# A change to a kernel

A Trainium2 kernel in raw Bass for eight cores. Each change is traced through the code before it is run; then its result is given, and at the end why.

## The inputs

From the reference program:

~~~python
kernel_name = 'mk_sandwich_d1_jaxref_1024_f8de48'
def setup_inputs(seed: int = 0):
    np.random.seed(seed)
    _w = jnp.asarray
    def _L0_attn_setup():
        import math
        import jax, jax.numpy as jnp
        import numpy as np
        NUM_HEAD = 16
        BLOCK_SIZE = 2048
        def get_slopes(n):
            def pow2(n):
                start = 2 ** (-2 ** (-(math.log2(n) - 3)))
                return [start * start ** i for i in range(n)]
            if math.log2(n).is_integer():
                return pow2(n)
            c = 2 ** math.floor(math.log2(n))
            return pow2(c) + get_slopes(2 * c)[0::2][:n - c]
        key = jax.random.key(seed)
        ks = jax.random.split(key, 5)
        B, T, C = (4, 2048, 1024)
        x = jax.random.normal(ks[0], (B, T, C), dtype=jnp.float32)
        Wq = 0.02 * jax.random.normal(ks[1], (C, C), dtype=jnp.float32)
        Wk = 0.02 * jax.random.normal(ks[2], (C, C), dtype=jnp.float32)
        Wv = 0.02 * jax.random.normal(ks[3], (C, C), dtype=jnp.float32)
        Wo = 0.02 * jax.random.normal(ks[4], (C, C), dtype=jnp.float32)
        return {'x': x, 'Wq': Wq, 'Wk': Wk, 'Wv': Wv, 'Wo': Wo}
    _L0_attn_in = _L0_attn_setup()
    def _L0_ffn_setup():
        import jax, jax.numpy as jnp
        import numpy as np
        E = 8
        TOP_K = 2
        LN_EPS = 1e-05
        def _layernorm(x, g, b):
            mu = jnp.mean(x, axis=-1, keepdims=True)
            var = jnp.var(x, axis=-1, keepdims=True)
            return (x - mu) * jax.lax.rsqrt(var + LN_EPS) * g + b
        key = jax.random.key(seed)
        ks = jax.random.split(key, 4)
        B, T, H, HF = (4, 2048, 1024, 2048)
        s_in = 1.0 / np.sqrt(H)
        s_hid = 1.0 / np.sqrt(HF)
        return {'x': jax.random.normal(ks[0], (B, T, H), dtype=jnp.float32), 'ln_g': jnp.ones((H,), dtype=jnp.float32), 'ln_b': jnp.zeros((H,), dtype=jnp.float32), 'rW': jax.random.normal(ks[1], (H, E), dtype=jnp.float32) * s_in, 'rb': jnp.zeros((E,), dtype=jnp.float32), 'W1': jax.random.normal(ks[2], (E, H, HF), dtype=jnp.float32) * s_in, 'b1': jnp.zeros((E, HF), dtype=jnp.float32), 'W2': jax.random.normal(ks[3], (E, HF, H), dtype=jnp.float32) * s_hid, 'b2': jnp.zeros((E, H), dtype=jnp.float32)}
    _L0_ffn_in = _L0_ffn_setup()
    _d = {
        "L0_attn_x": _L0_attn_in["x"],
        "L0_attn_Wq": _L0_attn_in["Wq"],
        "L0_attn_Wk": _L0_attn_in["Wk"],
        "L0_attn_Wv": _L0_attn_in["Wv"],
        "L0_attn_Wo": _L0_attn_in["Wo"],
        "L0_ffn_ln_g": _L0_ffn_in["ln_g"],
        "L0_ffn_ln_b": _L0_ffn_in["ln_b"],
        "L0_ffn_rW": _L0_ffn_in["rW"],
        "L0_ffn_rb": _L0_ffn_in["rb"],
        "L0_ffn_W1": _L0_ffn_in["W1"],
        "L0_ffn_b1": _L0_ffn_in["b1"],
        "L0_ffn_W2": _L0_ffn_in["W2"],
        "L0_ffn_b2": _L0_ffn_in["b2"],
    }
    _x0 = _d["L0_attn_x"]
    _d["L0_attn_x"] = jax.random.normal(jax.random.fold_in(jax.random.key(seed), 1), (8, 2048, 1024), dtype=_x0.dtype)
    del _x0
    return _d
~~~

## The kernel

This version passes the check below. Parts that the changes do not touch are left out, as marked.

~~~python
import math
import contextlib
import numpy as np
import concourse.bass as bass
import concourse.mybir as mybir
from concourse.bass_utils import run_bass_kernel_spmd
F32 = mybir.dt.float32
BF16 = mybir.dt.bfloat16
I32 = mybir.dt.int32
AF = mybir.ActivationFunctionType
ALU = mybir.AluOpType
AX = mybir.AxisListType.X
C = 1024
NH = 16
E = 8
HF = 2048
EPS = 1e-5
T = 2048
NC4 = 4
NPL = 23
BSZ = 256
TABR = 7 * 2048 + NPL * BSZ
SPARE = 256
KB = 1024
GRP = []
_f = 0
for _c in range(NC4):
    for _p in range(8):
        GRP.append((_c, _p, _f, 4 * _c + 4))
        _f += 4 * _c + 4
NST = _f
NIT = NST + 2
NG = len(GRP)
STEP = [(g, kb) for g in range(NG) for kb in range(GRP[g][3])]
SUBW = [128, 256] + [512] * 6
PLN = 3
def _slopes(n):
    start = 2 ** (-(2 ** (-(math.log2(n) - 3))))
    return [start * start ** i for i in range(n)]
def _mask_counts():
    cnt, n = {}, 0
    for s, (g, kb) in enumerate(STEP):
        if kb >= 4 * GRP[g][0]:
            n += 1
            cnt[s] = n
    return cnt
class Plan:
    def __init__(self):
# ... lines 49 to 59 left out
        for g in range(NG):
            c, p, f, kn = GRP[g]
            b = f + 2
            nc, np_ = (c, p + 1) if p < 7 else (c + 1, 0)
# ... lines 64 to 71 left out
                parts += [(k, i, npart) for i in range(npart)]
            m = len(its)
            for j, it in enumerate(its):
                lo, hi = -(-j * len(parts) // m), -(-(j + 1) * len(parts) // m)
                mine = parts[lo:hi]
                if lo == len(parts) or parts[lo][1] == 0:
                    self.special(it, due)
                for (k, i, npart) in mine:
                    if i == 0:
                        self.add(k)
                    self.at[it].append((self.num[k], i, npart))
                    if i == npart - 1:
                        self.end[it].append(self.num[k])
                        if k[0] == "O" and k[2] == 1:
                            o = k[1]
                            for nm, dl in (("sa", 1), ("r1", 3), ("x1", 4), ("sx", 5), ("r2", 7), ("u", 8), ("z", 9)):
                                self.pos[nm].setdefault(it + dl, []).append(o)
                            due.append([it + 11, ("Z", o)])
                        if k[0] == "X" and k[1] >= 5:
                            t = k[1]
                            for nm, dl in (("lns", -5), ("lnr", -3), ("lnz", -2)):
                                self.pos[nm].setdefault(max(it + dl, 0), []).append(t)
        assert not due, due
    def add(self, k):
        self.num[k] = len(self.unit)
        self.unit.append(k)
    def whole(self, it, k):
        self.add(k)
        npart = 4 if k[0] in "QKVO" else 1
        for i in range(npart):
            self.at[it].append((self.num[k], i, npart))
        self.end[it].append(self.num[k])
    def special(self, it, due):
        for d in sorted(due):
            if d[0] <= it:
                due.remove(d)
                kind, o = d[1]
                self.whole(it, d[1])
                if kind == "Z":
                    due.append([it + 3, ("R", o)])
                if kind == "R":
                    self.pos["e2"].setdefault(it + 2, []).append(o)
                    due.append([it + 3, ("P", o)])
                return
    def spread(self, c, p):
        o0 = 4 * (c - 1)
        t0 = 4 * (c + 1)
        if c == 0:
            return {0: [("V", t, 1) for t in range(4)] + [("X", 4)], 1: [("X", 5), ("V", 4, 0)],
                    2: [("X", 6), ("V", 4, 1)], 3: [("X", 7), ("V", 5, 0)], 4: [("V", 5, 1), ("V", 6, 0)],
                    5: [("V", 6, 1)], 6: [("V", 7, 0)], 7: [("V", 7, 1)]}[p]
        if c < 3:
            return {0: [("X", t0)],
                    1: [("X", t0 + 1), ("O", o0, 0), ("O", o0, 1)],
                    2: [("X", t0 + 2), ("V", t0, 0), ("V", t0, 1)],
                    3: [("X", t0 + 3), ("O", o0 + 1, 0), ("O", o0 + 1, 1)],
                    4: [("V", t0 + 1, 0), ("V", t0 + 1, 1), ("V", t0 + 2, 0)],
                    5: [("O", o0 + 2, 0), ("O", o0 + 2, 1), ("V", t0 + 2, 1)],
                    6: [("V", t0 + 3, 0), ("V", t0 + 3, 1)],
                    7: [("O", o0 + 3, 0), ("O", o0 + 3, 1)]}[p]
        if p in (1, 2, 4, 5):
            i = {1: 0, 2: 1, 4: 2, 5: 3}[p]
            return [("O", o0 + i, 0), ("O", o0 + i, 1)]
        return []
def build_core_program():
    nc = bass.Bass("TRN2", target_bir_lowering=False)
    def din(name, shape, dt):
        return nc.dram_tensor(name, shape, dt, kind="ExternalInput").ap()
    def dscr(name, shape, dt):
        return nc.dram_tensor(name, shape, dt, kind="Internal").ap()
    x_in = din("x", [T, C], F32)
    wq_in = din("wq", [128, 8, 1024], F32)
    wk_in = din("wk", [128, 8, 1024], F32)
    wv_in = din("wv", [128, 8, 1024], F32)
    wo_in = din("wo", [128, 8, 1024], F32)
    w1_in = din("w1", [E * 4 * 128, 4096], F32)
    w2_in = din("w2", [E * 4 * 128, 4096], F32)
    b1_in = din("b1h", [E * 128, 16], F32)
    b2_in = din("b2h", [E, C], F32)
    rw_in = din("rw", [128, 64], F32)
    cst_in = din("cst", [128, 96], F32)
    bfc_in = din("bfc", [128, 384], BF16)
    f_in = din("fac", [128, 1024], BF16)
    tab0_in = din("tab0", [TABR, 2], F32)
    z0_in = din("z0", [SPARE, C], BF16)
    y_out = nc.dram_tensor("y", [T, C], F32, kind="ExternalOutput").ap()
    x1d = dscr("x1d", [T, C], F32)
    accd = dscr("accd", [T + SPARE, C], F32)
    zd = dscr("zd", [T + SPARE, C], BF16)
    tab = dscr("tab", [TABR, 2], F32)
    tab4 = tab.rearrange("(r two) c -> r (two c)", two=2)
    pl = Plan()
    U = pl.unit
    N = pl.num
    MK = _mask_counts()
    slope = _slopes(NH)
    BLK = [p // 2 + (12 if p % 2 else 0) for p in range(NPL)]
    es = contextlib.ExitStack()
    with es:
        arena = es.enter_context(nc.sbuf_tensor("arena", [128, 208 * KB - 256], mybir.dt.uint8))
        base = nc.lookup_mloc(arena).addr
        def vt(name, shape, dt, off):
            return nc.alloc_sbuf_tensor_at(name, shape, dt, offset=base + off)
        WQ = vt("WQ", [128, 8192], BF16, 0)
        WK = vt("WK", [128, 8192], BF16, 16 * KB)
        WV = vt("WV", [128, 8192], BF16, 32 * KB)
        z1T = [vt("z1Ta", [128, 4096], BF16, 48 * KB), vt("z1Tb", [128, 4096], BF16, 56 * KB)]
        kT = vt("kT", [128, 16384], BF16, 64 * KB)
        VS = vt("VS", [128, 16384], BF16, 96 * KB)
        FS = vt("FS", [128, 1024], BF16, 128 * KB)
        WO = vt("WO", [128, 8192], BF16, 132 * KB)
        aT = [vt("aTa", [128, 4096], BF16, 148 * KB), vt("aTb", [128, 4096], BF16, 156 * KB)]
        slab = [vt("slab%d" % i, [128, 1024], BF16, (164 + 2 * i) * KB) for i in range(4)]
        qT = [vt("qTa", [128, 512], BF16, 172 * KB), vt("qTb", [128, 512], BF16, 173 * KB)]
        stg = vt("stg", [128, 512], F32, 174 * KB)
        den = vt("den", [128, 512], F32, 176 * KB)
        zTr = vt("zTr", [128, 1024], BF16, 178 * KB)
        xr = vt("xr", [128, 1024], F32, 180 * KB)
        z1s = vt("z1s", [128, 1024], BF16, 184 * KB)
        at_ = [vt("at0", [128, 1024], F32, 186 * KB), vt("at1", [128, 1024], F32, 190 * KB)]
        xt_ = [vt("xt0", [128, 1024], F32, 194 * KB), vt("xt1", [128, 1024], F32, 198 * KB)]
        zt = vt("zt", [128, 1024], BF16, 202 * KB)
        CB = 204 * KB
        cst = vt("cstS", [128, 96], F32, CB)
        bfc = vt("bfcS", [128, 384], BF16, CB + 384)
        rwg = vt("rwg", [128, 64], BF16, CB + 1152)
        rwb = vt("rwb", [128, 64], BF16, CB + 1280)
        rbc = vt("rbc", [128, 8], F32, CB + 1408)
        rwf = vt("rwf", [128, 64], F32, CB + 1440)
        st1 = vt("st1", [128, 32], F32, CB + 1696)
        stO = vt("stO", [128, 64], F32, CB + 1824)
        rsc = vt("rsc", [128, 128], F32, CB + 2080)
        mrun = vt("mrun", [128, 8], BF16, CB + 2592)
        mcur = vt("mcur", [128, 32], BF16, CB + 2624)
        epsv = vt("epsv", [128, 2], F32, CB + 2688)
        posi = vt("posi", [128, 4], I32, CB + 2720)
        dat = vt("dat", [128, 8], F32, CB + 2752)
        xh = [vt("xh%d" % i, [128, 1024], F32, (148 + 4 * i) * KB) for i in range(4)]
        z1h = [vt("z1h%d" % i, [128, 1024], BF16, (132 + 2 * i) * KB) for i in range(5)]
        ta = [vt("ta%d" % i, [128, 1024], F32, (64 + 4 * i) * KB) for i in range(4)]
        tx = [vt("tx%d" % i, [128, 1024], F32, (80 + 4 * i) * KB) for i in range(4)]
        tz = [vt("tz%d" % i, [128, 1024], BF16, (96 + 2 * i) * KB) for i in range(4)]
        tzT = [vt("tzT%d" % i, [128, 1024], BF16, (104 + 2 * i) * KB) for i in range(4)]
        tst = vt("tst", [128, 128], F32, 112 * KB)
        trs = vt("trs", [128, 512], F32, 113 * KB)
        tpos = vt("tpos", [128, 8], I32, 115 * KB)
        tdat = vt("tdat", [128, 16], F32, 115 * KB + 64)
        xsc = vt("xsc", [128, 1024], F32, 116 * KB)
        W1s = [vt("W1a", [128, 16384], BF16, 0), vt("W1b", [128, 16384], BF16, 64 * KB)]
        W2s = [vt("W2a", [128, 16384], BF16, 32 * KB), vt("W2b", [128, 16384], BF16, 96 * KB)]
        yb = [vt("yb%d" % i, [128, 2048], F32, (132 + 8 * i) * KB) for i in range(2)]
        hT = vt("hT", [128, 4096], BF16, 148 * KB)
        b2s = [vt("b2a", [128, 1024], F32, 156 * KB), vt("b2b", [128, 1024], F32, 160 * KB)]
        zg = [vt("zg%d" % i, [128, 2048], BF16, (164 + 4 * i) * KB) for i in range(3)]
        zT = [vt("zTa", [128, 2048], BF16, 176 * KB), vt("zTb", [128, 2048], BF16, 180 * KB)]
        b1s = [vt("b1s%d" % i, [128, 16], F32, 186 * KB + 64 * i) for i in range(3)]
        lst = [vt("lst%d" % i, [128, 4], F32, 187 * KB + 32 * i) for i in range(6)]
        toki = [vt("toki%d" % i, [128, 2], I32, 188 * KB + 32 * i) for i in range(6)]
        idx = vt("idx", [128, 7 * NPL], I32, 189 * KB)
        fst = vt("fst", [128, 16 * 20], F32, 190 * KB)
        x1f = vt("x1f", [128, 16384], F32, 64 * KB)
        accf = vt("accf", [128, 16384], F32, 0)
        ident = bfc[:, 0:128]
        ones = bfc[:, 128:256]
        cmask = bfc[:, 256:384]
        rev = cst[:, 0:8]
        kcst = cst[:, 8:16]
        bidx = cst[:, 16:16 + NPL]
        pcol = cst[:, 40:41]
        gcol = cst[:, 41:49]
        bcol = cst[:, 49:57]
        rbrow = cst[:, 57:65]
        tokf = cst[:, 65:81]
        PB = [es.enter_context(nc.psum_tensor("pb%d" % i, [128, 512], F32)) for i in range(8)]
        def pbf(i):
            return PB[i][:, :].bitcast(BF16)
        def ap(t, off, dims):
            a = t if isinstance(t, bass.AP) else t[:, :]
            return bass.AP(tensor=a.tensor, offset=a.offset + off, ap=[a.ap[0]] + dims)
        def sem(name):
            return es.enter_context(nc.semaphore(name))
        s_c, s_c2, s_small = sem("s_c"), sem("s_c2"), sem("s_small")
        s_init = sem("s_init")
        s_xh = [sem("s_xh%d" % i) for i in range(4)]
        s_x, s_st, s_rq, s_z1 = sem("s_x"), sem("s_st"), sem("s_rq"), sem("s_z1")
        s_wq, s_wk = [sem("s_wq%d" % i) for i in range(8)], [sem("s_wk%d" % i) for i in range(8)]
        s_wv, s_wo = [sem("s_wv0"), sem("s_wv1")], sem("s_wo")
        s_fu = sem("s_fu")
        s_f = [sem("s_f0"), sem("s_f1")]
        s_sc, s_ex, s_mk, s_pv = sem("s_sc"), sem("s_ex"), sem("s_mk"), sem("s_pv")
        s_dn, s_nm, s_rc, s_at = sem("s_dn"), sem("s_nm"), sem("s_rc"), sem("s_at")
        s_sa, s_r1, s_x1, s_sx, s_r2, s_u, s_z = (sem("s_sa"), sem("s_r1"), sem("s_x1"), sem("s_sx"), sem("s_r2"),
                                                  sem("s_u"), sem("s_z"))
        s_x0, s_x1s, s_us, s_zs = sem("s_x0"), sem("s_x1s"), sem("s_us"), sem("s_zs")
        s_m, s_d, s_e2, s_ps = sem("s_m"), sem("s_d"), sem("s_e2"), sem("s_ps")
        s_tab, s_ttab = [sem("s_tab0"), sem("s_tab1")], sem("s_ttab")
        s_dd = sem("s_dd")
        s_tx0 = [sem("s_tx0%d" % i) for i in range(4)]
        s_to, s_tsa, s_ta, s_tx, s_tsx, s_tr2, s_tu, s_tz_ = (sem("s_to"), sem("s_tsa"), sem("s_ta"), sem("s_tx"),
                                                             sem("s_tsx"), sem("s_tr2"), sem("s_tu"), sem("s_tz"))
        s_tzt, s_tze, s_trt, s_tlg, s_tm, s_td, s_te2, s_tp, s_tps = (
            sem("s_tzt"), sem("s_tze"), sem("s_trt"), sem("s_tlg"), sem("s_tm"), sem("s_td"), sem("s_te2"),
            sem("s_tp"), sem("s_tps"))
        s_idx = sem("s_idx")
        s_wf = [[sem("s_wf%d_%d" % (h, q)) for q in range(8)] for h in range(2)]
        s_ls = [sem("s_ls%d" % i) for i in range(6)]
        s_li = sem("s_li")
        s_zg = [sem("s_zg%d" % i) for i in range(3)]
        s_b1 = [sem("s_b1%d" % i) for i in range(3)]
        s_b2 = [sem("s_b20"), sem("s_b21")]
        s_t, s_te, s_h, s_ge, s_m2, s_ye, s_y, s_ad = (sem("s_t"), sem("s_te"), sem("s_h"), sem("s_ge"), sem("s_m2"),
                                                       sem("s_ye"), sem("s_y"), sem("s_ad"))
        s_x1l = [sem("s_x1l%d" % i) for i in range(4)]
        s_al = [sem("s_al%d" % i) for i in range(8)]
        s_fs, s_fr, s_fo, s_yo = sem("s_fs"), sem("s_fr"), sem("s_fo"), sem("s_yo")
        def evacuated(e, n):
            e.wait_ge(s_f[n % 2], n // 2 + 1)
        def off0(s):
            g, kb = STEP[s]
            return max(0, kb - 4 * GRP[g][0]) * 128
        block = es.enter_context(nc.Block())
        @block.sync
        def _(e):
            e.dma_start(out=xh[0][:, :], in_=x_in[0:128, :]).then_inc(s_xh[0], 16)
            e.dma_start(out=cst[:, :], in_=cst_in).then_inc(s_c, 16)
            e.dma_start(out=bfc[:, :], in_=bfc_in).then_inc(s_c, 16)
            for t in range(1, 4):
                e.dma_start(out=xh[t][:, :], in_=x_in[t * 128:(t + 1) * 128, :]).then_inc(s_xh[t], 16)
            e.dma_start(out=FS[:, :], in_=f_in).then_inc(s_c2, 16)
            e.dma_start(out=rwf[:, :], in_=rw_in).then_inc(s_c2, 16)
            e.dma_start(out=xr[:, :], in_=x_in[512:640, :]).then_inc(s_x, 16)
            e.dma_start(out=tab, in_=tab0_in).then_inc(s_dd, 16)
            e.dma_start(out=zd[T:T + SPARE, :], in_=z0_in).then_inc(s_dd, 16)
            e.dma_start(out=accd[T:T + SPARE, :], in_=x_in[0:SPARE, :]).then_inc(s_dd, 16)
            for it in range(NIT + 6):
                for t in pl.pos["lns"].get(it + 4, []) if it else \
                        [t for k in range(5) for t in pl.pos["lns"].get(k, [])]:
                    e.wait_ge(s_z1, t)
                    e.dma_start(out=xr[:, :], in_=x_in[t * 128:(t + 1) * 128, :]).then_inc(s_x, 16)
                for o in pl.pos["sa"].get(it, []):
                    if o >= 2:
                        e.wait_ge(s_x1s, 16 * (o - 1))
                        e.wait_ge(s_u, o - 1)
                    e.dma_start(out=xt_[o % 2][:, :], in_=x_in[o * 128:(o + 1) * 128, :]).then_inc(s_x0, 16)
                for o in pl.pos["x1"].get(it - 1, []):
                    e.wait_ge(s_x1, o + 1)
                    e.dma_start(out=x1d[o * 128:(o + 1) * 128, :], in_=xt_[o % 2][:, :]).then_inc(s_x1s, 16)
                    e.wait_ge(s_x1s, 16 * (o + 1))
                for o in pl.pos["z"].get(it - 1, []):
                    e.wait_ge(s_u, o + 1)
                    e.dma_start(out=accd[o * 128:(o + 1) * 128, :], in_=at_[o % 2][:, :]).then_inc(s_us, 16)
                    e.wait_ge(s_z, o + 1)
                    e.dma_start(out=zd[o * 128:(o + 1) * 128, :], in_=zt[:, :]).then_inc(s_zs, 16)
                    e.wait_ge(s_us, 16 * (o + 1))
                    e.wait_ge(s_zs, 16 * (o + 1))
            e.wait_ge(s_sc, 2 * NST)
            for i in range(4):
                e.dma_start(out=tx[i][:, :], in_=x_in[(12 + i) * 128:(13 + i) * 128, :]).then_inc(s_tx0[i], 16)
            for i in range(4):
                o = 12 + i
                e.wait_ge(s_tx, i + 1)
                e.dma_start(out=x1d[o * 128:(o + 1) * 128, :], in_=tx[i][:, :]).then_inc(s_x1s, 16)
                e.wait_ge(s_tz_, i + 1)
                e.dma_start(out=zd[o * 128:(o + 1) * 128, :], in_=tz[i][:, :]).then_inc(s_zs, 16)
                e.wait_ge(s_tu, i + 1)
                e.dma_start(out=accd[o * 128:(o + 1) * 128, :], in_=ta[i][:, :]).then_inc(s_us, 16)
            e.wait_ge(s_x1s, 16 * 16)
            e.wait_ge(s_m2, 16 * 22)
            for k in range(4):
                e.dma_start(out=x1f[:, k * 4096:(k + 1) * 4096].rearrange("p (t c) -> p t c", t=4),
                            in_=x1d[k * 512:(k + 1) * 512, :].rearrange("(t p) c -> p t c", p=128)
                            ).then_inc(s_x1l[k], 16)
            e.wait_ge(s_m2, 16 * 23)
            e.wait_ge(s_ad, 32 * NPL)
            for k in range(8):
                e.dma_start(out=accf[:, k * 2048:(k + 1) * 2048].rearrange("p (t c) -> p t c", t=2),
                            in_=accd[k * 256:(k + 1) * 256, :].rearrange("(t p) c -> p t c", p=128)
                            ).then_inc(s_al[k], 16)
            for t in range(16):
                e.wait_ge(s_fo, t + 1)
                e.dma_start(out=y_out[t * 128:(t + 1) * 128, :], in_=accf[:, t * 1024:(t + 1) * 1024]
                            ).then_inc(s_yo, 16)
            e.wait_ge(s_yo, 16 * 16)
        @block.gpsimd
        def _(e):
            def wqk(dc):
                e.dma_start(out=WQ[:, dc * 1024:(dc + 1) * 1024], in_=wq_in[:, dc, :]).then_inc(s_wq[dc], 16)
                e.dma_start(out=WK[:, dc * 1024:(dc + 1) * 1024], in_=wk_in[:, dc, :]).then_inc(s_wk[dc], 16)
            last_w = e.to_reg(E * 512 - 1)
            last_b2 = e.to_reg(E - 1)
            wqk(0)
            for half in range(2):
                e.dma_start(out=WV[:, :].rearrange("p (cc d) -> p cc d", cc=8)[:, :, half * 512:(half + 1) * 512],
                            in_=wv_in[:, :, half * 512:(half + 1) * 512]).then_inc(s_wv[half], 16)
                if half == 0:
                    wqk(1)
            for dc in range(2, 8):
                wqk(dc)
            for it in range(NIT + 6):
                if it == 10:
                    e.wait_ge(s_fu, N[("X", 4)] + 1)
                    e.dma_start(out=WO[:, :], in_=wo_in.rearrange("p cc d -> p (cc d)")).then_inc(s_wo, 16)
                for n in pl.end[it - 1] if 1 <= it <= NIT else []:
                    if U[n][0] == "P":
                        o = U[n][1]
                        if o == 0:
                            e.wait_ge(s_dd, 48)
                        e.wait_ge(s_ps, o + 1)
                        for k in range(2):
                            e.indirect_dma_start(
                                out=tab, out_offset=bass.IndirectOffsetOnAxis(
                                    posi[:, (o % 2) * 2 + k:(o % 2) * 2 + k + 1], 0),
                                in_=dat[:, (o % 2) * 4 + 2 * k:(o % 2) * 4 + 2 * k + 2], in_offset=None
                            ).then_inc(s_tab[o % 2], 16)
            e.wait_ge(s_fu, N[("K", 3, 7)] + 1)
            for q in range(4):
                e.dma_start(out=W1s[0][:, q * 4096:(q + 1) * 4096], in_=w1_in[q * 128:(q + 1) * 128, :]
                            ).then_inc(s_wf[0][q], 16)
            for q in range(4):
                e.dma_start(out=W2s[0][:, q * 4096:(q + 1) * 4096], in_=w2_in[q * 128:(q + 1) * 128, :]
                            ).then_inc(s_wf[0][4 + q], 16)
            e.wait_ge(s_tps, 1)
            for i in range(4):
                for k in range(2):
                    e.indirect_dma_start(
                        out=tab, out_offset=bass.IndirectOffsetOnAxis(tpos[:, k * 4 + i:k * 4 + i + 1], 0),
                        in_=tdat[:, (i * 2 + k) * 2:(i * 2 + k) * 2 + 2], in_offset=None).then_inc(s_ttab, 16)
            def list_gather(p):
                e.indirect_dma_start(out=lst[p % 6][:, :], out_offset=None, in_=tab4,
                                     in_offset=bass.IndirectOffsetOnAxis(idx[:, p:p + 1], 0)).then_inc(s_ls[p % 6], 16)
            def z_gather(p):
                e.wait_ge(s_li, p + 1)
                if p >= 3:
                    e.wait_ge(s_t, 2 * (p - 2))
                for i in range(2):
                    e.indirect_dma_start(out=zg[p % 3][:, i * 1024:(i + 1) * 1024], out_offset=None, in_=zd,
                                         in_offset=bass.IndirectOffsetOnAxis(toki[p % 6][:, i:i + 1], 0)).then_inc(s_zg[p % 3], 16)
            def b1_gather(p):
                if p >= 3:
                    e.wait_ge(s_ge, 16 * (p - 2))
                e.indirect_dma_start(out=b1s[p % 3][:, :], out_offset=None, in_=b1_in,
                                     in_offset=bass.IndirectOffsetOnAxis(idx[:, 6 * NPL + p:6 * NPL + p + 1], 0)).then_inc(s_b1[p % 3], 16)
            def b2_gather(p):
                if p >= 2:
                    e.wait_ge(s_y, p - 1)
                e.indirect_dma_start(out=b2s[p % 2][:, :], out_offset=None, in_=b2_in,
                                     in_offset=bass.IndirectOffsetOnAxis(idx[:, 5 * NPL + p:5 * NPL + p + 1], 0),
                                     bounds_check=last_b2, oob_is_err=False).then_inc(s_b2[p % 2], 16)
            def w_gather(p, q):
                h = p % 2
                if p >= 2:
                    if q < 4:
                        e.wait_ge(s_h, 16 * (p - 2) + 4 * (q + 1))
                    else:
                        e.wait_ge(s_m2, 16 * (p - 2) + 4 * (q - 3))
                src = w1_in if q < 4 else w2_in
                col = (1 + q % 4) * NPL + p
                dst = W1s[h] if q < 4 else W2s[h]
                e.indirect_dma_start(out=dst[:, (q % 4) * 4096:(q % 4 + 1) * 4096], out_offset=None, in_=src,
                                     in_offset=bass.IndirectOffsetOnAxis(idx[:, col:col + 1], 0),
                                     bounds_check=last_w, oob_is_err=False).then_inc(s_wf[h][q], 16)
            def y_scatter(p):
                e.wait_ge(s_y, p + 1)
                if p >= 1:
                    e.wait_ge(s_ad, 32 * p)
                for i in range(2):
                    e.indirect_dma_start(out=accd, out_offset=bass.IndirectOffsetOnAxis(toki[p % 6][:, i:i + 1], 0),
                                         in_=yb[p % 2][:, i * 1024:(i + 1) * 1024], in_offset=None,
                                         compute_op=ALU.add).then_inc(s_ad, 16)
            e.wait_ge(s_idx, 1)
            e.wait_ge(s_tab[0], 32 * 6)
            e.wait_ge(s_tab[1], 32 * 6)
            e.wait_ge(s_ttab, 16 * 8)
            for p in range(3):
                list_gather(p)
            e.wait_ge(s_zs, 16 * 16)
            z_gather(0)
            b1_gather(0)
            b2_gather(0)
            z_gather(1)
            e.wait_ge(s_us, 16 * 16)
            e.wait_ge(s_x1s, 16 * 16)
            for q in range(8):
                w_gather(1, q)
            b1_gather(1)
            b2_gather(1)
            for p in range(NPL + 1):
                if p + 3 < NPL:
                    if p >= 3:
                        e.wait_ge(s_y, p - 2)
                    list_gather(p + 3)
                if p + 2 < NPL:
                    z_gather(p + 2)
                    b1_gather(p + 2)
                if p >= 1:
                    y_scatter(p - 1)
                    if p + 1 < NPL:
                        b2_gather(p + 1)
                if p + 2 < NPL:
                    for q in range(8):
                        w_gather(p + 2, q)
            e.wait_ge(s_ad, 32 * NPL)
        @block.tensor
        def _(e):
            def unit_part(n, i, npart):
                k = U[n]
                kind = k[0]
                bk = 6 + n % 2
                if i == 0:
                    e.wait_ge(s_f[n % 2], n // 2)
                lo, hi = 8 * i // npart, 8 * (i + 1) // npart
                if kind == "X":
                    t = k[1]
                    e.wait_ge(s_z1, t + 1)
                    src = z1h[t] if t < 5 else z1s
                    for cc in range(8):
                        r = e.transpose(pbf(bk)[:, cc * 128:(cc + 1) * 128], src[:, cc * 128:(cc + 1) * 128], ident)
                elif kind in "QK":
                    c, dc = k[1], k[2]
                    W = WQ if kind == "Q" else WK
                    if i == 0:
                        e.wait_ge((s_wq if kind == "Q" else s_wk)[dc], 16)
                        for t in range(4 * c, 4 * c + 4):
                            evacuated(e, N[("X", t)])
                    for cc in range(lo, hi):
                        r = e.matmul(PB[bk][:, :], W[:, dc * 1024 + cc * 128:dc * 1024 + cc * 128 + 128],
                                     z1T[c % 2][:, cc * 512:(cc + 1) * 512], start=(cc == 0), stop=(cc == 7))
                elif kind == "V":
                    t, half = k[1], k[2]
                    c, j = t // 4, t % 4
                    if i == 0:
                        e.wait_ge(s_wv[half], 16)
                        evacuated(e, N[("X", t)])
                    for cc in range(lo, hi):
                        r = e.matmul(PB[bk][:, :], z1T[c % 2][:, cc * 512 + j * 128:cc * 512 + j * 128 + 128],
                                     WV[:, cc * 1024 + half * 512:cc * 1024 + half * 512 + 512],
                                     start=(cc == 0), stop=(cc == 7))
                elif kind == "O":
                    o, half = k[1], k[2]
                    c, j = o // 4, o % 4
                    if i == 0:
                        e.wait_ge(s_wo, 16)
                        e.wait_ge(s_at, 8 * (c + 1))
                    for cc in range(lo, hi):
                        r = e.matmul(PB[bk][:, :], aT[c % 2][:, cc * 512 + j * 128:cc * 512 + j * 128 + 128],
                                     WO[:, cc * 1024 + half * 512:cc * 1024 + half * 512 + 512],
                                     start=(cc == 0), stop=(cc == 7))
                elif kind == "Z":
                    o = k[1]
                    e.wait_ge(s_z, o + 1)
                    for cc in range(8):
                        r = e.transpose(pbf(bk)[:, cc * 128:(cc + 1) * 128], zt[:, cc * 128:(cc + 1) * 128], ident)
                elif kind == "R":
                    o = k[1]
                    evacuated(e, N[("Z", o)])
                    for cc in range(8):
                        r = e.matmul(PB[bk][:, 0:8], zTr[:, cc * 128:(cc + 1) * 128], rwg[:, cc * 8:cc * 8 + 8],
                                     start=(cc == 0), stop=(cc == 7))
                elif kind == "P":
                    o = k[1]
                    e.wait_ge(s_m, o + 1)
# ... lines 533 to 538 left out
                if i == npart - 1:
                    r.then_inc(s_fu, 1)
            def scores(s):
                g, kb = STEP[s]
                c, p, f, kn = GRP[g]
                q0 = off0(s)
                if kb == 0:
                    evacuated(e, N[("Q", c, p)])
                    evacuated(e, N[("K", c, p)])
                for hp in range(2):
# ... lines 549 to 551 left out
                    e.matmul(PB[2 * (s % 2) + hp][:, q0:512],
                             kT[r0:r0 + 64, p * 2048 + kb * 128:p * 2048 + kb * 128 + 128],
                             qT[g % 2][r0:r0 + 64, q0:512], start=True, stop=True,
                             tile_position=(r0, 0)).then_inc(s_sc, 1)
            def weighted(s):
                g, kb = STEP[s]
                c, p, f, kn = GRP[g]
                q0 = off0(s)
                if kb == 0 and g >= 1:
# ... lines 561 to 589 left out
            for it in range(NIT):
                if it < NST:
                    scores(it)
                for (n, i, npart) in pl.at[it]:
# ... lines 594 to 598 left out
            def out_part(i, lo, hi):
                for cc in range(lo, hi):
                    for half in range(2):
                        r = e.matmul(PB[tbk[i][half]][:, :], aT[1][:, cc * 512 + i * 128:cc * 512 + i * 128 + 128],
                                     WO[:, cc * 1024 + half * 512:cc * 1024 + half * 512 + 512],
                                     start=(cc == 0), stop=(cc == 7))
                return r
            e.wait_ge(s_ex, 2 * NST)
            e.wait_ge(s_at, 31)
            out_part(0, 0, 7)
# ... lines 609 to 645 left out
            def turn(p):
                e.wait_ge(s_zg[p % 3], 32 * (p // 3 + 1))
                for k in range(2):
                    if p >= 1:
                        e.wait_ge(s_te, 2 * (p - 1) + k + 1)
                    for j in range(4):
                        for i in range(2):
                            cc = 4 * k + j
                            r = e.transpose(pbf(6 + k)[:, j * 256 + i * 128:j * 256 + i * 128 + 128],
                                            zg[p % 3][:, i * 1024 + cc * 128:i * 1024 + cc * 128 + 128], ident)
                    r.then_inc(s_t, 1)
            e.wait_ge(s_tps, 1)
            turn(0)
            for p in range(NPL):
                h = p % 2
                e.wait_ge(s_te, 2 * (p + 1))
                for fc in range(16):
                    if fc % 4 == 0:
                        e.wait_ge(s_wf[h][fc // 4], 16 * (p // 2 + 1))
                    if 16 * p + fc >= 2:
                        e.wait_ge(s_ge, 16 * p + fc - 1)
                    for cc in range(8):
                        w0 = (fc // 4) * 4096 + cc * 512 + (fc % 4) * 128
                        r = e.matmul(PB[4 + fc % 2][:, 0:256], W1s[h][:, w0:w0 + 128],
                                     zT[h][:, cc * 256:(cc + 1) * 256], start=(cc == 0), stop=(cc == 7))
                    r.then_inc(s_h, 1)
# ... lines 672 to 675 left out
                for fc in range(16):
                    e.wait_ge(s_ge, 16 * p + fc + 1)
                    if fc % 4 == 0:
                        e.wait_ge(s_wf[h][4 + fc // 4], 16 * (p // 2 + 1))
                    for i in range(2):
                        for hs in range(2):
                            r = e.matmul(PB[2 * i + hs][:, :], hT[:, fc * 256 + i * 128:fc * 256 + i * 128 + 128],
                                         W2s[h][:, fc * 1024 + hs * 512:fc * 1024 + hs * 512 + 512],
                                         start=(fc == 0), stop=(fc == 15))
                    r.then_inc(s_m2, 1)
        @block.scalar
        def _(e):
            def rs(st, v, o):
                e.activation(st[:, o:o + 1], st[:, v:v + 1], AF.Ln, bias=epsv[:, 0:1], scale=1.0)
                e.drain()
                return e.activation(st[:, o + 1:o + 2], st[:, o:o + 1], AF.Exp, bias=0.0, scale=-0.5)
            def rs2(st, v, o):
                e.activation(st[:, o:o + 1], st[:, v:v + 1], AF.Ln, bias=epsv[:, 0:1], scale=1.0)
                e.drain()
                e.activation(st[:, o + 1:o + 2], st[:, o:o + 1], AF.Exp, bias=0.0, scale=-0.5)
                e.activation(st[:, o + 2:o + 3], st[:, o:o + 1], AF.Exp, bias=0.0, scale=-1.0)
                e.drain()
                e.activation(st[:, o + 3:o + 4], st[:, o + 2:o + 3], AF.Ln, bias=epsv[:, 1:2], scale=-EPS)
                e.drain()
                return e.activation(st[:, o + 4:o + 5], st[:, o + 3:o + 4], AF.Exp, bias=0.0, scale=-0.5)
            def ln_r(t):
                sp = st1[:, (t % 2) * 16:(t % 2) * 16 + 16]
                e.wait_ge(s_st, t + 1)
                rs(sp, 13, 14).then_inc(s_rq, 1)
# ... lines 705 to 707 left out
            for it in range(NIT + 20):
                if it < NST:
                    g, kb = STEP[it]
                    c, p, f, kn = GRP[g]
                    q0 = off0(it)
                    w = SUBW[p]
                    for hp in range(2):
                        h = 2 * p + hp
                        e.wait_ge(s_sc, 2 * it + hp + 1)
                        if it >= 4:
                            e.wait_ge(s_pv, it - 3)
# ... lines 719 to 724 left out
                for g in range(NG):
                    c, p, f, kn = GRP[g]
                    if f + kn + 1 == it:
                        e.wait_ge(s_pv, f + kn)
# ... lines 729 to 735 left out
                for n in pl.end[it] if it < NIT else []:
                    if U[n][0] == "O":
                        o, half = U[n][1], U[n][2]
                        e.wait_ge(s_fu, n + 1)
                        if o >= 2 and half == 0:
                            e.wait_ge(s_us, 16 * (o - 1))
                            e.wait_ge(s_z, o - 1)
                        e.copy(at_[o % 2][:, half * 512:(half + 1) * 512], PB[6 + n % 2][:, :]
                               ).then_inc(s_f[n % 2], 1)
                for t in pl.pos["lnr"].get(it, []):
# ... lines 746 to 756 left out
            def norm_in(i):
                st = tst[:, i * 32:i * 32 + 32]
                e.wait_ge(s_tsa, i + 1)
                rs(st, 13, 14)
                e.activation(st[:, 24:25], st[:, 12:13], AF.Copy, bias=0.0, scale=-1.0)
                e.drain()
                e.activation(st[:, 25:26], st[:, 24:25], AF.Copy, bias=0.0, scale=st[:, 15:16])
                e.drain()
                for half in range(2):
                    r = e.activation(ta[i][:, half * 512:(half + 1) * 512], PB[tbk[i][half]][:, :], AF.Identity,
                                     bias=st[:, 25:26], scale=st[:, 15:16])
                r.then_inc(s_ta, 1)
            def second(i):
                st = tst[:, i * 32:i * 32 + 32]
                e.wait_ge(s_tsx, i + 1)
                rs2(st, 17, 18).then_inc(s_tr2, 1)
            def evac_z(i):
                e.wait_ge(s_tzt, i + 1)
                e.copy(tzT[i][:, :], pbf(tbk[i][0])).then_inc(s_tze, 1)
# ... lines 776 to 805 left out
        def _(e):
            def stats(st, so, do, b0, b1):
                e.bn_stats(st[:, so:so + 6], b0)
                e.bn_stats(st[:, so + 6:so + 12], b1)
                e.drain()
                return e.bn_aggr(st[:, do:do + 2], st[:, so:so + 12])
            def halves(b):
                return b[:, 0:512], b[:, 512:1024]
            def ln_s(t):
                sp = st1[:, (t % 2) * 16:(t % 2) * 16 + 16]
                xb = xh[t] if t < 4 else xr
                if t < 4:
                    e.wait_ge(s_xh[t], 16)
                else:
                    e.wait_ge(s_x, 16 * (t - 3))
                if t >= 2:
                    e.wait_ge(s_z1, t - 1)
                stats(sp, 0, 12, *halves(xb)).then_inc(s_st, 1)
            def ln_z(t):
                sp = st1[:, (t % 2) * 16:(t % 2) * 16 + 16]
                xb = xh[t] if t < 4 else xr
                zb = z1h[t] if t < 5 else z1s
                e.wait_ge(s_rq, t + 1)
                if t >= 6:
                    e.wait_ge(s_fu, N[("X", t - 1)] + 1)
                e.tensor_scalar(zb[:, :], xb[:, :], sp[:, 12:13], sp[:, 15:16], ALU.subtract, ALU.mult
                                ).then_inc(s_z1, 1)
            def top2(q, nt, logits, bc_rb, rel):
                def b3(off):
                    return ap(q, off, [[8, nt], [1, 8]])
                def col(off):
                    return ap(q, off, [[1, nt]])
                def spread(off):
                    return ap(q, off, [[1, nt], [0, 8]])
# ... lines 840 to 865 left out
            def picks(q, nt, tok, dt_):
                s = 48 * nt
                e.tensor_scalar(ap(q, s + 14 * nt, [[1, nt]]), ap(q, s + 13 * nt, [[1, nt]]), 1.0, None, ALU.add)
                e.drain()
                e.reciprocal(ap(q, s + 15 * nt, [[1, nt]]), ap(q, s + 14 * nt, [[1, nt]]))
                e.drain()
                e.tensor_copy(ap(dt_, 1, [[4, nt]]), ap(q, s + 15 * nt, [[1, nt]]))
                e.tensor_tensor(ap(dt_, 3, [[4, nt]]), ap(q, s + 15 * nt, [[1, nt]]), ap(q, s + 13 * nt, [[1, nt]]),
                                ALU.mult)
                e.tensor_copy(ap(dt_, 0, [[4, nt], [2, 2]]), ap(tok, 0, [[1, nt], [0, 2]]))
            def rows(q, nt, ranks, rel, pos):
                s = 48 * nt
                for k in range(2):
                    r = e.tensor_tensor(ap(q, (32 + 8 * k) * nt, [[8, nt], [1, 8]]), ranks,
                                        ap(q, (16 + 8 * k) * nt, [[8, nt], [1, 8]]), ALU.mult)
                if rel is not None:
                    r.then_inc(rel, 1)
                e.drain()
                e.reduce_sum(ap(q, s + 6 * nt, [[1, 2 * nt]]), ap(q, 32 * nt, [[8, 2 * nt], [1, 8]]), axis=AX)
                e.drain()
                return e.tensor_tensor(pos, ap(q, s + 6 * nt, [[1, 2 * nt]]), ap(q, s + 8 * nt, [[1, 2 * nt]]), ALU.add)
            def evac(n):
                k = U[n]
                kind = k[0]
                bk = 6 + n % 2
                e.wait_ge(s_fu, n + 1)
                if kind == "X":
                    t = k[1]
# ... lines 894 to 950 left out
            for it in range(NIT + 20):
# ... lines 952 to 959 left out
                for g in range(NG):
                    c, p, f, kn = GRP[g]
                    if f + kn + 1 == it:
                        e.wait_ge(s_pv, f + kn)
# ... lines 964 to 969 left out
                for o in pl.pos["sa"].get(it, []):
                    evacuated(e, N[("O", o, 0)])
                    evacuated(e, N[("O", o, 1)])
                    if o >= 2:
                        e.wait_ge(s_r2, o - 1)
                    stats(stO[:, (o % 2) * 32:(o % 2) * 32 + 32], 0, 12, *halves(at_[o % 2])).then_inc(s_sa, 1)
                for o in pl.pos["x1"].get(it, []):
                    st = stO[:, (o % 2) * 32:(o % 2) * 32 + 32]
                    e.wait_ge(s_r1, o + 1)
                    e.wait_ge(s_x0, 16 * (o + 1))
                    e.tensor_scalar(at_[o % 2][:, :], at_[o % 2][:, :], st[:, 12:13], st[:, 15:16],
                                    ALU.subtract, ALU.mult)
                    e.drain()
                    e.tensor_tensor(xt_[o % 2][:, :], at_[o % 2][:, :], xt_[o % 2][:, :], ALU.add).then_inc(s_x1, 1)
                    e.drain()
                for o in pl.pos["sx"].get(it, []):
                    stats(stO[:, (o % 2) * 32:(o % 2) * 32 + 32], 0, 16, *halves(xt_[o % 2])).then_inc(s_sx, 1)
                for o in pl.pos["u"].get(it, []):
                    st = stO[:, (o % 2) * 32:(o % 2) * 32 + 32]
                    e.wait_ge(s_r2, o + 1)
                    e.tensor_scalar(at_[o % 2][:, :], xt_[o % 2][:, :], st[:, 16:17], st[:, 19:20],
                                    ALU.subtract, ALU.mult).then_inc(s_u, 1)
                    e.drain()
                for o in pl.pos["z"].get(it, []):
                    st = stO[:, (o % 2) * 32:(o % 2) * 32 + 32]
                    if o >= 1:
                        e.wait_ge(s_fu, N[("Z", o - 1)] + 1)
                        e.wait_ge(s_zs, 16 * o)
                    e.tensor_scalar(zt[:, :], at_[o % 2][:, :], st[:, 22:23], None, ALU.mult).then_inc(s_z, 1)
                for g in range(NG):
                    c, p, f, kn = GRP[g]
                    if f + kn + 2 == it:
                        if p == 0 and c >= 2:
                            e.wait_ge(s_fu, N[("O", 4 * (c - 2) + 3, 1)] + 1)
                        if p < PLN:
                            e.wait_ge(s_dn, g + 1)
# ... lines 1006 to 1013 left out
            def t_stats(i):
                e.wait_ge(s_to, i + 1)
                stats(tst[:, i * 32:i * 32 + 32], 0, 12, PB[tbk[i][0]][:, :], PB[tbk[i][1]][:, :]).then_inc(s_tsa, 1)
            def t_x1(i):
                st = tst[:, i * 32:i * 32 + 32]
                e.wait_ge(s_ta, i + 1)
                e.wait_ge(s_tx0[i], 16)
                e.tensor_tensor(tx[i][:, :], ta[i][:, :], tx[i][:, :], ALU.add).then_inc(s_tx, 1)
                e.drain()
                stats(st, 0, 16, *halves(tx[i])).then_inc(s_tsx, 1)
            def t_z(i):
                st = tst[:, i * 32:i * 32 + 32]
                e.wait_ge(s_tr2, i + 1)
                e.tensor_scalar(ta[i][:, :], tx[i][:, :], st[:, 16:17], st[:, 19:20], ALU.subtract, ALU.mult
                                ).then_inc(s_tu, 1)
                e.drain()
                e.tensor_scalar(tz[i][:, :], ta[i][:, :], st[:, 22:23], None, ALU.mult).then_inc(s_tz_, 1)
# ... lines 1031 to 1095 left out
            def tokens(p):
                e.wait_ge(s_ls[p % 6], 16 * (p // 6 + 1))
                if p >= 6:
                    e.wait_ge(s_ad, 32 * (p - 5))
                e.tensor_copy(toki[p % 6][:, :], ap(lst[p % 6], 0, [[2, 2]])).then_inc(s_li, 1)
            def turned(p):
                for k in range(2):
                    e.wait_ge(s_t, 2 * p + k + 1)
                    for j in range(4):
                        cc = 4 * k + j
                        r = e.tensor_scalar(zT[p % 2][:, cc * 256:(cc + 1) * 256], pbf(6 + k)[:, j * 256:(j + 1) * 256],
                                            gcol[:, cc:cc + 1], bcol[:, cc:cc + 1], ALU.mult, ALU.add)
                    r.then_inc(s_te, 1)
# ... lines 1109 to 1142 left out
def _host_consts():
    import ml_dtypes
    BF = ml_dtypes.bfloat16
# ... lines 1146 to 1166 left out
    def f32(a):
        return np.asarray(a, np.float32)
    def by_col(w):
        return np.ascontiguousarray(f32(w).reshape(8, 128, 8, 128).transpose(1, 2, 0, 3).reshape(128, 8, 1024))
    def by_row(w):
        return np.ascontiguousarray(f32(w).reshape(8, 128, 1024).transpose(1, 0, 2))
# ... lines 1173 to 1192 left out
~~~

## The check

Each version is built for the chip and then run in the instruction-level simulator with its race detector on. The run must end, and the outputs must be finite and agree with the reference within bounds. A version can fail by a data race, a semaphore race, a deadlock, NaN or inf, wrong values, a read of memory that it has not written, or a refusal by the build. The simulator fills memory that was never written with NaN and refuses most reads of bytes that still belong to an earlier tile.

## Change 1, to the kernel above

~~~diff
--- before.py
+++ after.py
@@ -209,7 +209,7 @@
         xh = [vt("xh%d" % i, [128, 1024], F32, (148 + 4 * i) * KB) for i in range(4)]
         z1h = [vt("z1h%d" % i, [128, 1024], BF16, (132 + 2 * i) * KB) for i in range(5)]
         ta = [vt("ta%d" % i, [128, 1024], F32, (64 + 4 * i) * KB) for i in range(4)]
-        tx = [vt("tx%d" % i, [128, 1024], F32, (80 + 4 * i) * KB) for i in range(4)]
+        tx = [xt_[0], xt_[1], xr, at_[0]]
         tz = [vt("tz%d" % i, [128, 1024], BF16, (96 + 2 * i) * KB) for i in range(4)]
         tzT = [vt("tzT%d" % i, [128, 1024], BF16, (104 + 2 * i) * KB) for i in range(4)]
         tst = vt("tst", [128, 128], F32, 112 * KB)
@@ -324,7 +324,11 @@
                     e.dma_start(out=zd[o * 128:(o + 1) * 128, :], in_=zt[:, :]).then_inc(s_zs, 16)
                     e.wait_ge(s_us, 16 * (o + 1))
                     e.wait_ge(s_zs, 16 * (o + 1))
-            e.wait_ge(s_sc, 2 * NST)
+            e.wait_ge(s_u, 12)
+            e.wait_ge(s_us, 16 * 12)
+            e.wait_ge(s_x1s, 16 * 12)
+            e.wait_ge(s_z, 12)
+            e.wait_ge(s_z1, 16)
             for i in range(4):
                 e.dma_start(out=tx[i][:, :], in_=x_in[(12 + i) * 128:(13 + i) * 128, :]).then_inc(s_tx0[i], 16)
             for i in range(4):
@@ -367,7 +371,28 @@
                     wqk(1)
             for dc in range(2, 8):
                 wqk(dc)
+            def first_w1(q):
+                e.dma_start(out=W1s[0][:, q * 4096:(q + 1) * 4096], in_=w1_in[q * 128:(q + 1) * 128, :]
+                            ).then_inc(s_wf[0][q], 16)
+            def first_w2(q):
+                e.dma_start(out=W2s[0][:, q * 4096:(q + 1) * 4096], in_=w2_in[q * 128:(q + 1) * 128, :]
+                            ).then_inc(s_wf[0][4 + q], 16)
+            it_c3 = GRP[24][2]
             for it in range(NIT + 6):
+                if it == it_c3 + 4:
+                    e.wait_ge(s_fu, N[("K", 3, 0)] + 1)
+                    e.wait_ge(s_fu, N[("V", 15, 1)] + 1)
+                    for q in range(3):
+                        first_w2(q)
+                if it == it_c3 + 16 * 2 + 4:
+                    e.wait_ge(s_fu, N[("K", 3, 3)] + 1)
+                    first_w1(0)
+                    first_w1(2)
+                if it == it_c3 + 16 * 6 + 4:
+                    e.wait_ge(s_fu, N[("K", 3, 7)] + 1)
+                    first_w1(1)
+                    first_w1(3)
+                    first_w2(3)
                 if it == 10:
                     e.wait_ge(s_fu, N[("X", 4)] + 1)
                     e.dma_start(out=WO[:, :], in_=wo_in.rearrange("p cc d -> p (cc d)")).then_inc(s_wo, 16)
@@ -383,13 +408,6 @@
                                     posi[:, (o % 2) * 2 + k:(o % 2) * 2 + k + 1], 0),
                                 in_=dat[:, (o % 2) * 4 + 2 * k:(o % 2) * 4 + 2 * k + 2], in_offset=None
                             ).then_inc(s_tab[o % 2], 16)
-            e.wait_ge(s_fu, N[("K", 3, 7)] + 1)
-            for q in range(4):
-                e.dma_start(out=W1s[0][:, q * 4096:(q + 1) * 4096], in_=w1_in[q * 128:(q + 1) * 128, :]
-                            ).then_inc(s_wf[0][q], 16)
-            for q in range(4):
-                e.dma_start(out=W2s[0][:, q * 4096:(q + 1) * 4096], in_=w2_in[q * 128:(q + 1) * 128, :]
-                            ).then_inc(s_wf[0][4 + q], 16)
             e.wait_ge(s_tps, 1)
             for i in range(4):
                 for k in range(2):
~~~

### Trace

1. The diff, hunk by hunk.
   - `tx` moves from 80..96 KB to `xt_[0]` (194..198 KB), `xt_[1]` (198..202 KB), `xr` (180..184 KB) and `at_[0]` (186..190 KB). Shape and dtype stay [128, 1024] F32.
   - Sync: `e.wait_ge(s_sc, 2 * NST)` goes. Waits on `s_u` 12, `s_us` 192, `s_x1s` 192, `s_z` 12 and `s_z1` 16 come before the four tail loads.
   - GpSimd: the eight loads of `W1s[0]` and `W2s[0]` move into the main loop in three batches, on `s_wf[0][q]`.
   - GpSimd: the old block after the loop, with its wait on K(3,7), goes.

2. When do the weight batches fire? The groups of c=0, 1, 2 take 32+64+96 steps, so `GRP[24][2]` is 192. The batches fire at it 196, 228 and 292. The loop runs to NIT+6 = 328, so all three are reached. Each q is loaded once: W2 0,1,2, then W1 0,2, then W1 1,3 and W2 3. Each `s_wf[0][q]` still gets 16 for p=0, and the next writer is `w_gather(2, q)`, behind `s_h` or `s_m2`. The F32-to-BF16 cast still goes from GpSimd, which is where the Trainium skill's DMA page puts casts.

3. Which bytes does the first batch take? W2 quarters of 8 KB: q0 32..40 and q1 40..48 (`WV`), q2 48..56 (`z1Ta`). The last reader of `WV` is V(15,1), waited for. `z1T[c % 2]` with c=2 is `z1Ta`; its readers are Q/K(2,·) and V(8..11,·), all numbered before K(3,0), which is built for group (3,0) during (2,7). X(12..15) evacuate to `z1Tb`. TensorE matmuls complete in program order, so `s_fu` at K(3,0)+1 covers them. Closed.

4. Second and third batches. W1 q0 is 0..8 KB, columns 0..4095 of `WQ`, so dc 0..3; q2 is the same half of `WK`. K(3,3) is waited for. Whether Q(3,3) is numbered before K(3,3) lies in the partly omitted `__init__`; nothing in the change alters it, and the old K(3,7) wait rested on the same order. Q(3,4) and later read 8..16 KB, untouched until K(3,7). W2 q3 takes 56..64 KB (`z1Tb`), whose last reader is the c=3 projections, also behind K(3,7).

5. Can the new GpSimd waits deadlock? GpSimd stops at it 228 until K(3,3), worked on by TensorE in about its 226. P(7) ends near 210, so its scatter has gone out. O(8,1) ends near 225, then Z is due +11 but comes near 241, R +3, P +3: about 247, after K(3,3). Its `posi`/`dat` slot belongs to o=6, scattered near 187. At 292 the wait is for K(3,7), worked on by TensorE in about its 290. P(11) comes near 306 and needs slot o=9. TensorE needs nothing that GpSimd holds back. No cycle follows.

6. Are the new tail loads ordered after the old users?
   - `xt_`: the `u` reads end with `s_u` 12, and the x1d stores with `s_x1s` 192.
   - `at_[0]`: the accd store of o=10 is in `s_us` 192; the `z` read of o=10 is in `s_z` 12. `O(11)` fills `at_[1]`.
   - `xr`: the last reader, `ln_z(15)`, is covered by `s_z1` 16.
   The Sync loop issues each store and waits for it in order, so 192 cannot be met by tail stores. All loads close.

7. What went with `s_sc`? It kept the loads off `kT` at 80..96 KB, and `tx` is no longer there. `ta` at 64..80 KB is written by `norm_in` after `s_tsa`, which follows `s_to` from TensorE behind all scores. Closed.

8. Now the other end: who reuses the new bytes after the tail? Before the change, 80..96 KB was inside `W1s[1]`, and `w_gather(1, q)` stands after `e.wait_ge(s_x1s, 16 * 16)`. That wait was the release of `tx` after the x1d stores. The new places have different successors:
   - `at_[0]`, 186..190 KB: `b1s` at 186, `lst` at 187, `toki` at 188, `idx` at 189 KB.
   - `xr`, 180..184 KB: `zT[1]`.
   - `xt_`: no printed FFN buffer at 194..202 KB.

9. Is `lst` ordered after the store of `tx[3]`? The reader is `e.dma_start(out=x1d[o * 128:(o + 1) * 128, :], in_=tx[i][:, :]).then_inc(s_x1s, 16)` with i=3, o=15. It is finished only when `s_x1s` reaches 256. `list_gather(0)` writes `lst[0]`, bytes 187 KB.. of each partition, that is bytes 1024.. of `at_[0]`. Its GpSimd waits are `s_idx` 1, `s_tab` 192 twice, `s_ttab` 128 and, earlier, `s_tps` 1. These carry the routing of tile 15, hence follow `s_tx` 4, which started the store; none is the store's completion. `e.wait_ge(s_x1s, 16 * 16)` comes only after the three list gathers, `z_gather(0)`, `b1_gather(0)`, `b2_gather(0)` and `z_gather(1)`. `b1_gather(0)` writes 186 KB, the head of the same buffer.

10. Does `s_zs` 256 help? It comes after the list gathers, and it counts zd stores. The Trainium skill's DMA page says completion on one issuing queue is not FIFO and that only the full semaphore shows a DMA is done; either way the `idx` write and the list gathers stand before this wait.

11. VectorE on the same bytes: `idx` (644 bytes at 189 KB) must be filled before `s_idx`, and `tokens(0)` writes `toki[0]` at 188 KB after `s_ls`. `turned(1)` writes `zT[1]` over `tx[2]`, behind `s_t`, which needs `s_zg[1]`, which needs `s_zs` but no `s_x1s`. VectorE's own reads of `tx[3]` in `t_z(3)` precede these, but the DMA's read is another matter. The lines between `t_z` and `tokens` are left out; a wait on `s_x1s` there could close the case. The old layout gave VectorE no printed need for one: no tail x1d store read bytes it reused.

12. Weighing. Weight batches, load guards and the queue cycle hold. The fault is the release of `tx[3]`: the x1d store reads `at_[0]` while `idx`, `lst` and `toki` are written with no printed wait on `s_x1s`. In time the routing chain is long, so the values would probably be right, but a race detector that wants an ordering should flag it, first at the `idx` write or `list_gather(0)`. The forecast is a data race, with doubt left by the unseen VectorE lines.

Verdict before the run: it fails with a data race (chance of passing: 27 in 100).

### Result

The version failed with a data race.

~~~text
RaceCondition: Single-core race (core 0)
WRITE(idx_139) without proper synchronization with prior op READ(at0_65) that updates s_x1s to 256, but this WRITE only waited on s_x1s >= 192. The prior op is SDMA packets on HWDGE queue of SP (qSPDynamicHW) engines 0,1,2,3,4,5,6,7,8,9,10,11,12,13,14,15 (#84 on engine 0).
Prior Instruction I-348 :  SP DMACopy out=[dt.float32@x1d_set+1966080:[[1024, 128], [1, 1024]]] in=[dt.float32@at0_65_set:[[1024, 128], [1, 1024]]] queue=qSPDynamicHW mode=Copy oob_is_err=True cce_op=AluOpType.bypass single_packet=False ant_dge_precooked=True  update:S[s_x1s]+=16
Current Instruction I-18096 : DVE TensorScalarPtr out=[dt.int32@idx_139_set:[[161, 128], [1, 23]]] in=[dt.float32@xsc_109_set+512:[[1024, 128], [1, 23]], 1024, dt.float32@xsc_109_set+544:[[1024, 128], [1, 23]]] op0=AluOpType.mult reverse0=False op1=AluOpType.add reverse1=False apply_transpose=False is_tensor_scalar_addr=False is_scalar_tensor_tensor=True is_tensor_tensor_scan=False negate_second_output=False 
~~~

## Trying a fix

Steps 8, 9 and 11 found this fault: `at0` is `tx[3]`, I-348 is its store to row 1920 of `x1d`, and DVE writes `idx` at 189 KB knowing only `s_x1s` 192, not 256. A repair must keep `tx[3]` off 186..190 KB.

~~~diff
--- before.py
+++ after.py
@@ -210,5 +210,5 @@
         z1h = [vt("z1h%d" % i, [128, 1024], BF16, (132 + 2 * i) * KB) for i in range(5)]
         ta = [vt("ta%d" % i, [128, 1024], F32, (64 + 4 * i) * KB) for i in range(4)]
-        tx = [xt_[0], xt_[1], xr, at_[0]]
+        tx = [xt_[0], xt_[1], xr, at_[1]]
         tz = [vt("tz%d" % i, [128, 1024], BF16, (96 + 2 * i) * KB) for i in range(4)]
         tzT = [vt("tzT%d" % i, [128, 1024], BF16, (104 + 2 * i) * KB) for i in range(4)]
@@ -229,5 +229,5 @@
         toki = [vt("toki%d" % i, [128, 2], I32, 188 * KB + 32 * i) for i in range(6)]
         idx = vt("idx", [128, 7 * NPL], I32, 189 * KB)
-        fst = vt("fst", [128, 16 * 20], F32, 190 * KB)
+        fst = vt("fst", [128, 16 * 20], F32, 184 * KB)
         x1f = vt("x1f", [128, 16384], F32, 64 * KB)
         accf = vt("accf", [128, 16384], F32, 0)
@@ -467,7 +467,7 @@
             b1_gather(0)
             b2_gather(0)
+            e.wait_ge(s_x1s, 16 * 16)
             z_gather(1)
             e.wait_ge(s_us, 16 * 16)
-            e.wait_ge(s_x1s, 16 * 16)
             for q in range(8):
                 w_gather(1, q)
~~~

`at_[1]` is free after the waits for 12 and 192, and `fst` leaves it for 184 KB, where only `z1s` lay. `turned(1)` now follows `s_x1s` 256 through `s_zg[1]` and `s_t`. All sixteen x1d stores are issued before the last zd store, so the moved wait adds no cycle. Counts and the space total stay. The risk is a second fault in left-out lines or in the early weight loads; a pass is likely. Chance of passing: 84 in 100.

The patched version passed the check.

The pass confirms that the three hunks together clear the reported race; neither the move of `fst` nor the earlier wait is proven necessary. The patched version was not run on a chip. The patch cures the fault by placing the tile elsewhere. The try said that a repair must keep `tx[3]` off 186..190 KB, which is too strict: waits for `s_x1s` 256 before the `idx` write on VectorE and before `list_gather(0)` and `b1_gather(0)` on GpSimd would also order the writes after the store. That form was not run. All of `tx` stays out of `kT`, and the early weight loads stay.

## Why change 1 failed

The rule comes from the Trainium skill's DMA page: only the full completion increment shows that a DMA is done. The tail chain from `s_tx` shows that the store could start, never that it has finished reading. Before the change `tx` lay at 80 to 96 KB, under `W1s[1]`, and `w_gather(1, q)` comes after `e.wait_ge(s_x1s, 16 * 16)`.

The missing order is therefore real on a chip. Whether the store would still be reading after the long routing chain is not run, so corrupted x1 rows are possible rather than certain.

The trace in hindsight. The forecast was right. Step 9 decided it, with step 11 naming the `idx` write. The message settles step 11's doubt about unseen lines before that write. Step 5's iteration numbers lean on the partly omitted `__init__`, and step 4 says so for Q before K.

To carry over. When a buffer moves to a new address, list every later tenant of the new bytes and check that each one's first write is ordered after every DMA that reads the old tenant, as by its full completion count, since the wait that released the old address may come too late.
